# A change to a kernel

A Trainium2 kernel in raw Bass. Each change is traced through the code before it is run; then its result is given, and at the end why.

## The inputs

From the reference program:

~~~python
kernel_name = 'mk_conv_preact_d4_conv_nchw512_r2_067964'
~~~

The reference program's inputs, by name, type and shape:

~~~text
x: float32 [256, 256, 7, 7]
L0_conv_labels: int32 [256]
L0_conv_weight: float32 [42871, 256, 1, 1]
L0_conv_bias: float32 [42871]
L1_conv_w_qkv: float32 [768, 256, 1, 1]
L1_conv_w_dw: float32 [768, 1, 5, 5]
L1_conv_w_pw: float32 [768, 16, 1, 1]
L1_conv_w_proj: float32 [256, 512, 1, 1]
L1_conv_bn_gamma: float32 [256]
L1_conv_bn_beta: float32 [256]
L1_conv_bn_mean: float32 [256]
L1_conv_bn_var: float32 [256]
L2_conv_weight: float32 [1, 32, 1, 1]
L2_conv_bias: float32 [1, 32, 1, 1]
L2_conv_one: float32 [1, 32, 1]
L2_conv_zero: float32 [1, 32, 1]
L2_conv_theta: float32 [1, 2, 1, 1]
L2_conv_scale: float32 [1]
L3_conv_Wq: float32 [32, 256]
L3_conv_Wk: float32 [32, 256]
L3_conv_Wv: float32 [256, 256]
L3_conv_gamma: float32 [1]
~~~

## The kernel

This version passes the check below. Parts that the changes do not touch are left out, as marked.

~~~python
C = 256
HW = 7
S = HW * HW
NB = 16
YB = HW * NB
COLS = S * NB
HALF = COLS // 2
KT = C // 128
GS = 8
D = 16
MT = 6
TAPS = 5
PR = 2 * S
HC = 4
VC = 2 * D + 1
# ... lines 16 to 22 stand in the diff
    eng.sem_inc(met, 1)
def setup_phase(nc, bass, mybir, ins, W, n_classes):
    from contextlib import ExitStack
    f32, i32 = mybir.dt.float32, mybir.dt.int32
    ALU = mybir.AluOpType
    AX = mybir.AxisListType
    ctx = ExitStack()
    with ctx:
        def sb(name, shape, dt=f32):
            return ctx.enter_context(nc.sbuf_tensor(name, shape, dt))
        def ps(name, shape):
            return ctx.enter_context(nc.psum_tensor(name, shape, f32))
        def sem(name):
            return ctx.enter_context(nc.semaphore(name))
# ... lines 37 to 59 left out
        loaded, labels_in = sem("loaded"), sem("labels_in")
        step = sem("step_v")
        ranked, found, turned = sem("ranked"), sem("found"), sem("turned")
        first_ok, place_ok, index_ok = sem("first_ok"), sem("place_ok"), sem("index_ok")
        gathered = sem("gathered")
        bn_rooted, bn_eps = sem("bn_rooted"), sem("bn_eps")
        loads = [
            (W["w_qkv"][:, :, :], ins["w_qkv"]), (W["w_proj"][:, :, :], ins["w_proj"]),
            (W["wv"][:, :, :], ins["wv"]), (W["wqk"][:, :, :], ins["wqk"]),
            (W["mask8"][:, :], ins["c_mask8"]), (W["mask_vo"][:, :], ins["c_mask_vo"]),
# ... lines 70 to 79 left out
        def _(sp):
            sp.dma_start(lab_row_i[:, :], ins["labels"].partition_broadcast(128)).then_inc(labels_in, 16)
            sp.dma_start(lab_col_i[:, :], ins["labels_by_row"]).then_inc(labels_in, 16)
            for dst, src in loads:
                sp.dma_start(dst, src).then_inc(loaded, 16)
            sp.wait_ge(loaded, 16 * len(loads))
        @block.vector
        def _(v):
# ... lines 88 to 99 left out
            link(v.tensor_tensor(same[:, :, :], same[:, :, :], earlier[:, :, :], ALU.mult))
            link(v.tensor_reduce(dups[:, :], same[:, :, :], AX.X, ALU.add))
# ... lines 102 to 104 left out
            for t in range(KT):
                v.tensor_scalar(place[:, t, :], iota[:, :], rank[:, t:t + 1], first[:, t:t + 1],
                                ALU.is_equal, ALU.mult).then_inc(place_ok, 1)
            v.wait_ge(found, 1)
            link(v.tensor_copy(uniq[:, :], p_uniq[:, :]))
            link(v.tensor_scalar(negative[:, :], uniq[:, :], 0.0, float(n_classes), ALU.is_lt, ALU.mult))
            link(v.tensor_tensor(wrapped[:, :], uniq[:, :], negative[:, :], ALU.add))
# ... lines 112 to 114 left out
            link(v.tensor_tensor(W["bn_scale"][:, :], bn_std[:, :], bn[:, 0, :], ALU.mult))
            link(v.tensor_tensor(bn_t[:, :], bn[:, 2, :], W["bn_scale"][:, :], ALU.mult))
            link(v.tensor_tensor(W["bn_shift"][:, :], bn[:, 1, :], bn_t[:, :], ALU.subtract))
# ... lines 118 to 120 left out
        def _(pe):
            pe.wait_ge(first_ok, 1)
            for u in range(KT):
                for t in range(KT):
                    mm = pe.matmul(p_rank[:, u:u + 1], greater[:, t, 128 * u:128 * u + 128],
                                   first[:, t:t + 1], start=(t == 0), stop=(t == KT - 1))
            mm.then_inc(ranked, 1)
            pe.wait_ge(place_ok, KT)
            for u in range(KT):
                for t in range(KT):
                    mm = pe.matmul(p_uniq[:, u:u + 1], place[:, t, 128 * u:128 * u + 128],
                                   lab_col[:, t:t + 1], start=(t == 0), stop=(t == KT - 1))
            mm.then_inc(found, 1)
            pe.wait_ge(gathered, 64)
            for u in range(KT):
                for t in range(KT):
                    mm = pe.transpose(p_w[:, t, 128 * u:128 * u + 128],
                                      rows[:, u, 128 * t:128 * t + 128], W["ident"][:, :])
            mm.then_inc(turned, 1)
        @block.gpsimd
        def _(pool):
            pool.wait_ge(loaded, 16 * len(loads))
            pool.tensor_scalar(bn_t[:, :], bn[:, 3, :], 1e-5, None, ALU.add).then_inc(bn_eps, 1)
# ... lines 144 to 153 left out
def layer_one_phase(nc, bass, mybir, ins, W, dram, chunks):
# ... lines 155 to 158 left out
    AX = mybir.AxisListType
    ctx = ExitStack()
    qt, agg, xpart, x2_out = dram
    with ctx:
        def sb(name, shape):
            return ctx.enter_context(nc.sbuf_tensor(name, shape, f32))
        def ps(name):
            return ctx.enter_context(nc.psum_tensor(name, [128, 512], f32))
        def sem(name):
            return ctx.enter_context(nc.semaphore(name))
        TW = KT * COLS
# ... lines 170 to 175 stand in the diff
        agg_out = sb("agg_out", [128, 2, DB_CH, PR])
        pwbd = sb("pwbd", [128, MT, 128])
        o = sb("o", [128, 2, 2, COLS])
        qr = sb("qr", [128, 4, 2 * PR])
        kT = sb("kT", [PR, 2, 2, 128])
        vT = sb("vT", [PR, 2, 2, 2, HC, VC])
        vk = sb("vk", [128, 2, 2, 2, VO])
# ... lines 183 to 189 stand in the diff
        std = sb("std", [128, KT * NB])
        root = sb("root", [128, KT * NB])
        error = sb("error", [128, KT * NB])
        p_qkv = [ps("p_qkv0"), ps("p_qkv1")]
        p_turn, p_vk, p_out, p_dw = ps("p_turn"), ps("p_vk"), ps("p_out"), ps("p_dw")
        p_g = [ps("p_g0"), ps("p_g1")]
        out_of = p_out[:, :].rearrange("p (r n) -> p r n", r=2)
        turned_of = p_turn[:, :].rearrange("p (r n) -> p r n", r=2)
        def tiles(ap):
            return ap.rearrange("p (t n) -> p t n", n=COLS)
        xa = [tiles(half_a[:, 0:TW]), tiles(half_a[:, TW:2 * TW])]
        z = [tiles(half_a[:, 2 * TW:3 * TW]), tiles(z_odd[:, :])]
        y = tiles(half_a[:, 3 * TW:4 * TW])
        raw = half_b[0:PR, :].rearrange("r (e w n) -> r e w n", e=2, w=8)
        ag = [tiles(half_a[:, 0:MT * COLS]), tiles(half_b[:, 0:MT * COLS])]
        x_in = [sem("x_in0"), sem("x_in1")]
        xb_in = [sem("xb_in0"), sem("xb_in1")]
        xb_st = [sem("xb_st0"), sem("xb_st1")]
        raw_st = [sem("raw_st0"), sem("raw_st1")]
        qd_in = [sem("qd_in0"), sem("qd_in1")]
        tw_in = [sem("tw_in0"), sem("tw_in1")]
# ... lines 211 to 218 stand in the diff
        k_ok, v_ok = sem("k_ok"), sem("v_ok")
        vk_mm, vk_ev, out_mm, den_ok, rden_ok, on_ok = sem("vk_mm"), sem("vk_ev"), sem("out_mm"), sem("den_ok"), sem("rden_ok"), sem("on_ok")
        ot_mm, o_ev, xb_ok = sem("ot_mm"), sem("o_ev"), sem("xb_ok")
        dw_mm, dw_ev = sem("dw_mm"), sem("dw_ev")
        def by_image(ap):
            return ap.rearrange("p t (b s) -> p t b s", b=NB)
        def over_positions(ap):
            return ap.unsqueeze(3).to_broadcast([128, KT, NB, S])
        def wait(eng, s, count):
            if count > 0:
                eng.wait_ge(s, count)
        UN = 8
# ... lines 231 to 237 stand in the diff
            first, last = FILL_RANGE[F // FILLS]
            return first + (F % FILLS) * (last - first + 1) // FILLS
        fills = {}
        for F in range(2 * FILLS):
            fills.setdefault(step_of_fill(F), []).append(F)
# ... lines 243 to 281 stand in the diff
            wait(pe, qr_ok, G)
            wait(pe, o_ev, G - 3)
            for pr in range(2):
                mm = pe.transpose(p_turn[:, PR * pr:PR * pr + PR], raw[:, e, 2 * w2 + pr, 0:128], W["ident"][0:PR, 0:PR])
            mm.then_inc(q_mm, 1)
        def pe_pointwise(pe, G):
            c, e, w2 = (G - GA) // UN, G % UN // 4, G % 4
            if G == GA:
                pe.wait_ge(pw_in, 16)
# ... lines 291 to 300 stand in the diff
                w = 2 * w2 + pr
                for j in range(2):
                    m = 3 * e + 1 + j
# ... lines 304 to 309 stand in the diff
            pe.wait_ge(v_ok, 2 * (G + 1))
            wait(pe, vk_ev, 2 * G)
            for pr in range(2):
                for c in range(HC):
                    mm = pe.matmul(p_vk[32 * c:32 * c + 32, 2 * VC * pr:2 * VC * pr + 2 * VC],
                                   kT[:, G % 2, pr, 32 * c:32 * c + 32], vT[:, G % 2, pr, :, c, :],
                                   start=True, stop=True)
            mm.then_inc(vk_mm, 1)
        def pe_out(pe, G):
            pe.wait_ge(vk_ev, 2 * (G + 1))
            pe.wait_ge(qr_ok, G + 1)
            wait(pe, on_ok, G)
            for pr in range(2):
                for i in range(2):
                    at = PR * pr + S * i
                    mm = pe.matmul(out_of[64 * i:64 * i + S, pr, 0:VO], qr[:, G % 4, at:at + S], vk[:, G % 2, pr, i, :],
                                   start=True, stop=True)
            mm.then_inc(out_mm, 1)
        def pe_out_turn(pe, G):
            pe.wait_ge(on_ok, G + 1)
            wait(pe, o_ev, G)
            pe.wait_ge(qr_ok, min(G + 4, GT))
            for pr in range(2):
                mm = pe.transpose(turned_of[:, pr, 0:128], oN[:, G % 2, pr, :], W["ident"][:, :])
            mm.then_inc(ot_mm, 1)
        def pe_fill(pe, F):
            h, f = F // FILLS, F % FILLS
# ... lines 337 to 343 stand in the diff
            for s in range(3):
                for cp in range(2):
                    ch = DB_CH * 2 * (f // DB_FILLS) + DB_CH * cp + 3 * (f % DB_FILLS) + s
                    mm = pe.matmul(p_dw[NP * cp:NP * cp + NP, PR * s:PR * s + PR], qd[:, QB % 2, :, ch - QB_CH * qb],
                                   tw[:, SB % 2, :, 6 * (F % SB_FILLS) + 2 * s + cp, :], start=True, stop=True)
            mm.then_inc(dw_mm, 1)
        def pe_group(pe, what, n, k):
            i = turn[what, n, k]
# ... lines 352 to 362 stand in the diff
            else:
                m, h = k // 2, k % 2
                pe.wait_ge(o_ev, UN * (n + 1))
                q0 = 0 if n < chunks else 2
                for e in range(2):
                    mm = pe.matmul(bank[:, 0:HALF], W["w_proj"][:, q0 + e, 128 * m:128 * m + 128],
# ... lines 369 to 389 stand in the diff
            fill(0)
            if 0 <= g - 3 < GT:
                pe_out(pe, g - 3)
            pe_slot(pe, g, "b")
            fill(1)
            if 0 <= g - 4 < GT:
# ... lines 396 to 398 left out
        def v_k(v, G):
            e, w2 = G % UN // 4, G % 4
            v.wait_ge(raw_ev, 2 * G + 2)
            wait(v, vk_mm, G - 1)
            v.tensor_scalar(kT[:, G % 2, :, :], raw[:, e, 2 * w2:2 * w2 + 2, 128:256], 0.0, None, ALU.max).then_inc(k_ok, 1)
        def v_vk(v, G):
            v.wait_ge(vk_mm, G + 1)
            wait(v, out_mm, G - 1)
            dst = vk[:, G % 2, :, :, :].rearrange("p r i n -> p (r i) n")
            src = p_vk[:, 0:4 * VC].rearrange("p (k n) -> p k n", k=4)
            v.tensor_tensor(dst[:, :, 0:128].rearrange("p k (c n) -> p k c n", c=HC),
                            src[:, :, 0:2 * D].unsqueeze(2).to_broadcast([128, 4, HC, 2 * D]),
                            W["mask_vo"][:, 0:128].rearrange("p (c n) -> p c n", c=HC).unsqueeze(1).to_broadcast([128, 4, HC, 2 * D]),
                            ALU.mult).then_inc(vk_ev, 1)
            v.tensor_tensor(dst[:, :, 128:VO], src[:, :, 2 * D:VC].to_broadcast([128, 4, 8]),
                            W["mask_vo"][:, 128:VO].unsqueeze(1).to_broadcast([128, 4, 8]),
                            ALU.mult).then_inc(vk_ev, 1)
        def v_norm_out(v, G):
            v.wait_ge(out_mm, G + 1)
            v.tensor_scalar(den[:, :, :], out_of[:, :, 128:VO], 1e-15, None, ALU.add).then_inc(den_ok, 1)
# ... lines 419 to 422 left out
            v.tensor_tensor(oN[:, G % 2, :, :].rearrange("p r (h d) -> p r h d", h=8),
                            out_of[:, :, 0:128].rearrange("p r (h d) -> p r h d", h=8),
                            rden[:, :, :].unsqueeze(3).to_broadcast([128, 2, 8, D]), ALU.mult).then_inc(on_ok, 1)
        def group(key):
            return p_g[turn[key] % 2]
        def v_group(v, what, n, k):
            if what == "sum":
# ... lines 430 to 451 stand in the diff
                                ALU.mult, ALU.add).then_inc(pg_read, 1)
            elif what == "scale":
                at = 2 * n + k
                flat = rstd[:, :, :].rearrange("p t b -> p (t b)")
                v.wait_ge(std_ok, at + 1)
                v.reciprocal(root[:, :], std[:, :]).then_inc(guess_ok, 1)
                v.wait_ge(guess_ok, at + 1)
                v.tensor_tensor(error[:, :], root[:, :], var[:, :], ALU.mult).then_inc(error_ok, 1)
                v.wait_ge(error_ok, 2 * at + 1)
                v.scalar_tensor_tensor(error[:, :], error[:, :], -0.5, root[:, :], ALU.mult, ALU.mult).then_inc(error_ok, 1)
# ... lines 462 to 472 stand in the diff
                cols = xa[n % 2][:, m, HALF * h:HALF * h + HALF]
                v.scalar_tensor_tensor(cols, group(("l0", n, k))[:, 0:HALF], W["b_sub"][:, m:m + 1], cols,
                                       ALU.add, ALU.add).then_inc(pg_read, 1)
            else:
                m, h = k // 2, k % 2
                v.wait_ge(pg_mm, turn["proj", n, k] + 1)
                if k == 0:
                    if n < chunks:
                        v.wait_ge(xb_ok, 2 * (n + 1))
                    else:
                        v.wait_ge(xb_in[n % 2], 16 * ((n - chunks) // 2 + 1))
                cols = xb[:, n % 2, m, HALF * h:HALF * h + HALF]
# ... lines 485 to 494 stand in the diff
            v_slot(v, g, "a")
            if 0 <= g - 2 < GT:
                v_vk(v, g - 2)
            v_slot(v, g, "b")
# ... lines 499 to 514 stand in the diff
                a.activation(vT[:, G % 2, :, i, :, 0:2 * D], src.rearrange("r q (c n) -> r q c n", c=HC), ACT.Copy,
                             scale=W["image_of"][:, i:i + 1]).then_inc(v_ok, 1)
        def a_kv_of_agg(a, G):
            a.wait_ge(pw_mm, G - GA + 1)
            src = p_qkv[G % 2][0:PR, :].rearrange("r (q n) -> r q n", q=2)
            wait(a, vk_mm, G - 1)
            a.activation(kT[:, G % 2, :, :], src[:, :, 0:128], ACT.Relu)
            a_v(a, G, src[:, :, 128:256])
        def a_q(a, G):
            a.wait_ge(q_mm, G + 1)
            wait(a, out_mm, G - 3)
            a.activation(qr[:, G % 4, :], p_turn[:, 0:2 * PR], ACT.Relu).then_inc(qr_ok, 1)
        def a_fill(a, F):
            DB = F // DB_FILLS
            a.wait_ge(dw_mm, F + 1)
            if F % DB_FILLS == 0:
                wait(a, agg_st[DB % 2], 32 * (DB // 2))
            at = 3 * (F % DB_FILLS)
            a.activation(agg_out[:, DB % 2, at:at + 3, :].rearrange("p s n -> p (s n)"), p_dw[:, 0:3 * PR],
                         ACT.Copy).then_inc(dw_ev, 1)
        def a_out(a, G):
            P, e, w2 = G // UN, G % UN // 4, G % 4
            a.wait_ge(ot_mm, G + 1)
            if G % UN == 0 and P >= 2:
                a.wait_ge(pg_mm, turn["proj", P - 2, 3] + 1)
            a.activation(o[:, P % 2, e, 2 * PR * w2:2 * PR * w2 + 2 * PR].rearrange("p (r i s) -> p r i s", r=2, i=2),
# ... lines 541 to 553 stand in the diff
            wait(a, guess_ok, at)
            a.activation(std[:, :], var[:, :], ACT.Sqrt).then_inc(std_ok, 1)
        def a_residual(a, P):
            a.wait_ge(pg_read, turn["l0", P, 3] + 1)
            wait(a, xb_st[P % 2], 16 * (P // 2))
            for m in range(KT):
                a.activation(xb[:, P % 2, m, :], xa[P % 2][:, m, :], ACT.Identity,
                             bias=W["bn_shift"][:, m:m + 1]).then_inc(xb_ok, 1)
        def a_step(a, g):
            c, u = g // UN, g % UN
            def fill(slot):
                F = fill_in(g, slot)
# ... lines 566 to 577 stand in the diff
                a.wait_ge(raw_ev, 2 * G + 2)
# ... lines 579 to 584 stand in the diff
                a_out(a, g - 4)
# ... lines 586 to 592 stand in the diff
            sp.dma_start(xa[n % 2], ins["x"][n]).then_inc(x_in[n % 2], 16)
        def sp_store_raw(sp, c, e):
            sp.wait_ge(raw_ev, 16 * c + 8 * e + 8)
            h, w0 = c // (chunks // 2), UN * (c % (chunks // 2))
            sp.dma_start(qt[h][:, w0:w0 + UN, QKV * e:QKV * e + QKV], raw[:, e, :, :]).then_inc(raw_st[e], 16)
        def sp_load_part(sp, P):
            sp.wait_ge(xb_st[P % 2], 16 * (P // 2))
            sp.dma_start(xb[:, P % 2, :, :], xpart[P - chunks]).then_inc(xb_in[P % 2], 16)
        def sp_store_part(sp, P):
# ... lines 602 to 615 stand in the diff
            for i in range(2):
                for p0, p1 in ((0, S - 1), (S - 1, S)):
                    sp.dma_start(tw[S * i + p0:S * i + p1, SB % 2, i, :, :],
                                 ins["w_toep"][p0:p1, SB_CH * sb_:SB_CH * sb_ + SB_CH, :]).then_inc(tw_in[SB % 2], 16)
        def sp_store_agg(sp, DB):
            per = FILLS // DB_FILLS
            h, db = DB // per, DB % per
            sp.wait_ge(dw_ev, DB_FILLS * (DB + 1))
            for cp in range(2):
# ... lines 625 to 636 stand in the diff
                sp.wait_ge(qr_ok, GA)
                sp.wait_ge(k_ok, GA)
                for e in range(2):
# ... lines 640 to 673 stand in the diff
        block = ctx.enter_context(nc.Block())
        @block.sync
        def _(sp):
            for n in range(2):
                sp.dma_start(xa[n], ins["x"][n]).then_inc(x_in[n], 16)
            sp.dma_start(pwbd[:, :, :], ins["w_pw"]).then_inc(pw_in, 16)
# ... lines 680 to 682 left out
            for g in range(FIRST, LAST + 1):
                sp_step(sp, g)
            for b in range(2):
                sp.wait_ge(xb_st[b], 16 * chunks)
        @block.tensor
        def _(pe):
            pe.wait_ge(ones_ok, 5)
            for g in range(FIRST, LAST + 1):
                pe_step(pe, g)
        @block.vector
        def _(v):
# ... lines 694 to 699 left out
            for g in range(FIRST, LAST + 1):
                v_step(v, g)
        @block.scalar
        def _(a):
            for g in range(FIRST, LAST + 1):
# ... lines 705 to 708 left out
def gate_and_attention_phase(nc, bass, mybir, W, x2, out, ins, chunks):
# ... lines 710 to 713 left out
    AX = mybir.AxisListType
    ctx = ExitStack()
    G = C // GS
    GR = 2 * G
    BH = NB // 2
    with ctx:
        def sb(name, shape):
            return ctx.enter_context(nc.sbuf_tensor(name, shape, f32))
        def ps(name, shape):
            return ctx.enter_context(nc.psum_tensor(name, shape, f32))
        def sem(name):
            return ctx.enter_context(nc.semaphore(name))
        x2_in = sb("x2", [128, KT, COLS])
        x2_gate = sb("x2_gate", [128, KT, COLS])
        x3 = [sb("x3_0", [128, KT, COLS]), sb("x3_1", [128, KT, COLS]), sb("x3_2", [128, KT, COLS])]
        def normed(it, k):
            return x2_in if k == 0 else x3[it % 3]
        def scaled(it, k):
            return z2 if k == 0 else z3[it % 2]
        x4 = sb("x4", [128, KT, COLS])
        zc = [sb("zc2", [128, KT, COLS]), sb("zc3", [128, KT, COLS])]
        z2 = sb("z2", [128, KT, COLS])
        z3 = [sb("z3_0", [128, KT, COLS]), sb("z3_1", [128, KT, COLS])]
        sq = [sb("sq2", [128, KT, COLS]), sb("sq3", [128, KT, COLS])]
        stat = [sb("stat2", [128, KT * NB]), sb("stat3", [128, KT * NB])]
        mean = [sb("mean2", [128, KT, NB]), sb("mean3", [128, KT, NB])]
        var = [sb("var2", [128, KT * NB]), sb("var3", [128, KT * NB])]
        rstd = [sb("rstd2", [128, KT, NB]), sb("rstd3", [128, KT, NB])]
        prod = sb("prod", [128, KT, COLS])
        gapped = sb("gapped", [128, KT, COLS])
# ... lines 744 to 770 left out
        qv = sb("qv", [128, KT, NB])
        gapc = sb("gapc", [128, KT * NB])
        gapm = sb("gapm", [128, KT, NB])
# ... lines 774 to 777 left out
        f_sb = sb("f_sb", [G + 2, COLS])
        g_sb = sb("g_sb", [G + 2, COLS])
# ... lines 780 to 797 left out
        sems = {name: sem("p2_" + name) for name in names}
        def done(ins_, name):
            return ins_.then_inc(sems[name], 1)
        def wait(eng, name, count):
            if not isinstance(count, int) or count > 0:
                eng.wait_ge(sems[name], count)
        def by_image(ap):
            return ap.rearrange("p t (b s) -> p t b s", b=NB)
        def over_positions(ap):
            return ap.unsqueeze(3).to_broadcast([128, KT, NB, S])
# ... lines 808 to 820 left out
        def v_sum(v, it, k):
# ... lines 822 to 826 left out
            done(v.tensor_reduce(stat[k][:, :], by_image(normed(it, k)[:, :, :]), AX.X, ALU.add), f"sum{k + 2}")
        def v_mean(v, it, k):
            wait(v, f"g_mm{k + 2}", 2 * it + 1)
            wait(v, f"centred{k + 2}", it)
            done(v.tensor_scalar(mean[k][:, :, :].rearrange("p t b -> p (t b)"), p_wide[:, k, 0:KT * NB],
                                 1.0 / (GS * S), None, ALU.mult), f"mean{k + 2}")
        def v_centre(v, it, k):
            wait(v, f"mean{k + 2}", it + 1)
            wait(v, f"z{k + 2}", it)
            done(v.tensor_tensor(by_image(zc[k][:, :, :]), by_image(normed(it, k)[:, :, :]),
                                 over_positions(mean[k][:, :, :]), ALU.subtract), f"centred{k + 2}")
            if k == 0:
                wait(v, "gapm", it)
                done(v.scalar_tensor_tensor(gapc[:, :], stat[0][:, :], 1.0 / S,
                                            mean[0][:, :, :].rearrange("p t b -> p (t b)"),
                                            ALU.mult, ALU.subtract), "gapc")
        def v_square_sum(v, it, k):
            wait(v, f"squared{k + 2}", it + 1)
            if k == 0:
                wait(v, "gapc", it + 1)
            done(v.tensor_reduce(stat[k][:, :], by_image(sq[k][:, :, :]), AX.X, ALU.add), f"sum{k + 2}")
        def v_var(v, it, k):
            wait(v, f"g_mm{k + 2}", 2 * it + 2)
            done(v.tensor_scalar(var[k][:, :], p_wide[:, k, 0:KT * NB], 1.0 / (GS * S), 1e-5,
                                 ALU.mult, ALU.add), f"var{k + 2}")
        def v_scale(v, it, k):
# ... lines 853 to 857 left out
            done(v.tensor_tensor(by_image(scaled(it, k)[:, :, :]), by_image(zc[k][:, :, :]),
                                 over_positions(rstd[k][:, :, :]), ALU.mult), f"z{k + 2}")
# ... lines 860 to 862 left out
        def v_gap(v, it):
# ... lines 864 to 866 left out
            done(v.tensor_tensor(gapm[:, :, :].rearrange("p t b -> p (t b)"), gapc[:, :],
                                 rstd[0][:, :, :].rearrange("p t b -> p (t b)"), ALU.mult), "gapm")
        def v_hot(v, it):
            wait(v, "s_ev", it + 1)
            v_then(v, it, v.tensor_reduce(best[:, :], g_image(s_sb[:, :]), AX.X, ALU.max), "best")
# ... lines 872 to 874 left out
            v_then(v, it, v.tensor_tensor(hot[:, :], hot[:, :], countdown[:, :], ALU.mult), "counted")
            v_then(v, it, v.tensor_reduce(last[:, :], g_image(hot[:, :]), AX.X, ALU.max), "last")
            done(v.tensor_tensor(g_image(hot_exact[:, :]), g_image(hot[:, :]), g_over(last[:, :]),
                                 ALU.is_equal), "hot")
        def v_dist(v, it):
            v_then(v, it, v.tensor_scalar(idx[:, :], last[:, :], -1.0, float(S), ALU.mult, ALU.add), "idx")
            for r in range(1, HW):
                if r == 1:
                    i = v.tensor_scalar(row[:, :], idx[:, :], float(HW * r), None, ALU.is_ge)
                else:
                    i = v.scalar_tensor_tensor(row[:, :], idx[:, :], float(HW * r), row[:, :], ALU.is_ge, ALU.add)
                done(i, "row")
                wait(v, "row", (HW - 1) * it + r)
            v_then(v, it, v.scalar_tensor_tensor(col[:, :], row[:, :], -float(HW), idx[:, :],
                                                 ALU.mult, ALU.add), "col")
            for k, at in enumerate((row, col)):
                done(v.tensor_tensor(dist[:, k, :].rearrange("g (b y) -> g b y", b=BH),
                                     ruler[:, :].rearrange("g (b y) -> g b y", b=BH),
                                     at[:, :].unsqueeze(2).to_broadcast([GR, BH, HW]), ALU.subtract), "apart")
            wait(v, "apart", 2 * it + 2)
            for k in range(2):
                done(v.tensor_scalar(dist[:, k, :], dist[:, k, :], W["theta"][:, k:k + 1], None, ALU.mult), "dist")
        def v_picked(v, it):
            for t in range(KT):
                wait(v, "hot_mm", 2 * it + t + 1)
                done(v.tensor_tensor(by_half(prod[:, t, :]), by_half(z2[:, t, :]), rows_by_half(t),
                                     ALU.mult), "picked")
            wait(v, "picked", 2 * it + 2)
            v_then(v, it, v.tensor_reduce(qv[:, :, :], by_image(prod[:, :, :]), AX.X, ALU.add), "qv")
            done(v.tensor_tensor(by_image(prod[:, :, :]), by_image(z2[:, :, :]),
                                 over_positions(qv[:, :, :]), ALU.mult), "prod")
# ... lines 906 to 995 left out
        def pe_stat(pe, it, k, n):
            wait(pe, f"sum{k + 2}", 2 * it + n + 1)
            if n == 1:
                wait(pe, f"mean{k + 2}", it + 1)
            else:
                wait(pe, f"var{k + 2}", it)
# ... lines 1002 to 1007 left out
        def pe_group_sum(pe, src, name):
            for t in range(KT):
                for i in range(2):
                    mm = pe.matmul(p_group[G * i:G * i + G, 0, 0:HALF], sel[:, t, :], by_half(src[:, t, :])[:, i],
                                   start=(t == 0), stop=(t == KT - 1))
            done(mm, name)
        def pe_spread(pe, sel_rows, src, t, name):
            for i in range(2):
                mm = pe.matmul(p_rows[t][:, i, 0:HALF], sel_rows[G * i:G * i + G, t, :],
# ... lines 1017 to 1041 left out
        def pe_fg(pe, it):
            wait(pe, "z3", it + 1)
            wait(pe, "x4_ok", 2 * it - 1)
            for t in range(KT):
                for h in range(2):
                    mm = pe.matmul(p_a[2 * G * h:2 * G * h + 2 * G, 0, 0:HALF], W["wqk"][:, t, :],
                                   z3[it % 2][:, t, HALF * h:HALF * h + HALF], start=(t == 0), stop=(t == KT - 1))
            done(mm, "fg_mm")
        def pe_scores(pe, it):
            wait(pe, "fg_ev", 4 * it + 4)
            for h in range(2):
                for q in range(4):
                    f, g = (two_images(t[:, :], 4 * h + q) for t in (f_sb, g_sb))
                    mm = pe.matmul(p_a[0:PR, h, PR * q:PR * q + PR], g, f, start=True, stop=True)
                done(mm, "score_mm")
        def pe_hh(pe, it, n):
# ... lines 1058 to 1062 left out
            for q in range(2):
                for t in range(KT):
                    mm = pe.matmul(p_b[0:PR, n % 2, C * q:C * q + C], two_images(z3[it % 2][:, t, :], 2 * n + q),
                                   W["wv"][:, t, :], start=(t == 0), stop=(t == KT - 1))
                done(mm, "hh_mm")
        def pe_turn(pe, it):
            wait(pe, "probs", it + 1)
            for h in range(2):
                wait(pe, "hh_ev", 4 * it + 3 + h)
                for q in range(4):
                    mm = pe.transpose(p_b[0:PR, h, PR * q:PR * q + PR], sc[:, h, q, :], W["ident"][0:PR, 0:PR])
                done(mm, "bt_mm")
        def pe_out(pe, it, m):
            for h in range(2):
# ... lines 1077 to 1079 left out
                for q in range(4):
                    mm = pe.matmul((p_a, p_b)[m][:, h, PR * q:PR * q + PR],
# ... lines 1082 to 1112 left out
        def a_square(a, it, k):
            wait(a, f"centred{k + 2}", it + 1)
            done(a.activation(sq[k][:, :, :], zc[k][:, :, :], ACT.Square), f"squared{k + 2}")
# ... lines 1116 to 1118 left out
        def a_gap(a, it):
            wait(a, "gap_mm", it + 1)
            done(a.activation(gap_sim[:, :], p_group[0:GR, 0, 0:HALF], ACT.Copy,
                              scale=W["g_par"][:, 2:3]), "gap_ev")
# ... lines 1123 to 1176 left out
        def g_root(g, it, k):
            wait(g, f"var{k + 2}", it + 1)
# ... lines 1179 to 1226 left out
        def _(sp):
            for dst, src in loads:
                sp.dma_start(dst, src).then_inc(sems["consts"], 16)
            bodies(sp, sp_body)
            sp.wait_ge(sems["stored"], 16 * chunks)
# ... lines 1232 to 1256 left out
def program(nc, ins, out, chunks, n_classes):
# ... lines 1258 to 1262 left out
    xpart = nc.dram_tensor("x1_scratch", (chunks, 128, KT, COLS), f32, kind="Internal").ap()
    qt = nc.dram_tensor("qkv_scratch", (2, PR, NP, 3 * C), f32, kind="Internal").ap()
    agg = nc.dram_tensor("agg_scratch", (2, NP, 3 * C, PR), f32, kind="Internal").ap()
    ctx = ExitStack()
    with ctx:
        W = {}
# ... lines 1269 to 1274 left out
        ):
            W[name] = ctx.enter_context(nc.sbuf_tensor(name, shape, f32))
# ... lines 1277 to 1301 left out
def kernel(x, L0_conv_labels, L0_conv_weight, L0_conv_bias, L1_conv_w_qkv, L1_conv_w_dw, L1_conv_w_pw,
# ... lines 1303 to 1311 left out
    chunks = x.shape[0] // NB
# ... lines 1313 to 1320 left out
    w_qkv = heads(wq).reshape(3 * C, KT, 128).transpose(2, 1, 0)
    w_pw = heads(np.asarray(L1_conv_w_pw).reshape(3 * C, D)).reshape(MT, 8, D, D)
    pwbd = np.zeros((8, D, MT, 8, D), np.float32)
# ... lines 1324 to 1327 left out
    f, slot, cp = np.ogrid[0:C // 2, 0:3, 0:2]
# ... lines 1329 to 1359 left out
~~~

## The check

Each version is built for the chip and then run in the instruction-level simulator with its race detector on. The run must end, and the outputs must be finite and agree with the reference within bounds. A version can fail by a data race, a semaphore race, a deadlock, NaN or inf, wrong values, a read of memory that it has not written, or a refusal by the build. The simulator fills memory that was never written with NaN and refuses most reads of bytes that still belong to an earlier tile.

## Change 1, to the kernel above

~~~diff
--- before.py
+++ after.py
@@ -16,7 +16,8 @@
 VO = 128 + 8
 QKV = 3 * 128
 NP = 64
-QB_FILLS, SB_FILLS, DB_FILLS = 16, 4, 8
+QB_FILLS, SB_FILLS, DB_FILLS = 16, 4, 4
+QD_PARTS = 4
 QB_CH, SB_CH, DB_CH = 6 * QB_FILLS, 6 * SB_FILLS, 3 * DB_FILLS
 BIG = 1e30
 def settle(eng, met):
@@ -170,6 +171,7 @@
         half_a = sb("half_a", [128, 4 * TW])
         half_b = sb("half_b", [128, 2 * 8 * QKV])
         z_odd = sb("z_odd", [128, TW])
+        sq = sb("sq", [128, KT, COLS])
         xb = sb("xb", [128, 2, KT, COLS])
         qd = sb("qd", [PR, 2, NP, QB_CH])
         tw = sb("tw", [PR, 2, 2, SB_CH, S])
@@ -183,7 +185,7 @@
         rden = sb("rden", [128, 2, 8])
         den = sb("den", [128, 2, 8])
         oN = sb("oN", [128, 2, 2, 128])
-        stat = sb("stat", [128, KT * NB])
+        stat = sb("stat", [128, 2, KT * NB])
         mean = sb("mean", [128, KT, NB])
         var = sb("var", [128, KT * NB])
         rstd = sb("rstd", [128, KT, NB])
@@ -211,8 +213,9 @@
         agg_st = [sem("agg_st0"), sem("agg_st1")]
         ag_in = [sem("ag_in0"), sem("ag_in1")]
         pw_in, ones_ok, blank_ok = sem("pw_in"), sem("ones_ok"), sem("blank_ok")
-        summed, mean_ok, centred, squared = sem("summed"), sem("mean_ok"), sem("centred"), sem("squared")
-        rstd_ok, scaled = sem("rstd_ok"), sem("scaled")
+        summed = [sem("summed0"), sem("summed1")]
+        centred, squared = [sem("centred0"), sem("centred1")], [sem("squared0"), sem("squared1")]
+        rstd_ok, scaled = sem("rstd_ok"), [sem("scaled0"), sem("scaled1")]
         std_ok, guess_ok, error_ok = sem("std_ok"), sem("guess_ok"), sem("error_ok")
         pg_mm, pg_read = sem("pg_mm"), sem("pg_read")
         qkv_mm, raw_ev, q_mm, qr_ok, pw_mm = sem("qkv_mm"), sem("raw_ev"), sem("q_mm"), sem("qr_ok"), sem("pw_mm")
@@ -231,7 +234,7 @@
         GA = UN * chunks
         GT = 2 * GA
         NP2 = 2 * chunks
-        FIRST, LAST = -UN - 1, GT + UN
+        FIRST, LAST = -UN - 3, GT + UN + 1
         FILLS = 3 * C // 6
         FILL_RANGE = ((GA // 2 + 4, GA - 6), (GA + 5, GA + 48))
         def step_of_fill(F):
@@ -243,39 +246,36 @@
         def fill_in(g, slot):
             mine = fills.get(g, [])
             return mine[slot] if slot < len(mine) else None
-        PE_AT = {(1, "b"): [("stat", 1)], (2, "c"): [("l0", 0)], (3, "a"): [("l0", 1)], (3, "b"): [("l0", 2)],
-                 (3, "c"): [("l0", 3)], (4, "b"): [("stat", 2)], (5, "a"): [("proj", 0)], (5, "c"): [("proj", 1)],
-                 (6, "a"): [("stat", 3)], (6, "b"): [("proj", 2)], (7, "a"): [("proj", 3)], (7, "c"): [("stat", 0)]}
-        V_AT = {(0, "a"): [("centre", 0)], (1, "a"): [("square_sum", 0)], (1, "c"): [("var", 0)], (2, "b"): [("scale", 0)],
-                (3, "a"): [("l0", 0)], (3, "b"): [("l0", 1)], (3, "c"): [("l0", 2)], (4, "a"): [("l0", 3), ("sum", 1)],
-                (4, "c"): [("centre", 1)], (5, "b"): [("proj", 0)], (5, "c"): [("square_sum", 1)],
-                (6, "a"): [("proj", 1)], (6, "b"): [("var", 1)], (6, "c"): [("proj", 2)],
-                (7, "a"): [("scale", 1)], (7, "b"): [("proj", 3), ("sum", 0)]}
-        def chunk_for(g, what, k):
-            c, u = g // UN, g % UN
-            if what == "proj":
-                return c - 1 if 0 <= c - 1 < NP2 else None
-            ahead = (what, k) in (("sum", 0), ("stat", 0))
-            n = c + 2 if ahead else c + 1
-            return n if 0 <= n < chunks else None
+        PE_AT = {(0, "a"): [("stat", 1, 1)], (1, "c"): [("l0", 0, 1)], (2, "a"): [("l0", 1, 1)], (2, "b"): [("l0", 2, 1)],
+                 (3, "a"): [("l0", 3, 1)], (4, "b"): [("stat", 2, 1)], (4, "c"): [("proj", 0, -1)],
+                 (6, "a"): [("stat", 3, 1), ("stat", 0, 2)], (6, "b"): [("proj", 1, -1)], (6, "c"): [("proj", 2, -1)],
+                 (7, "b"): [("proj", 3, -1)]}
+        V_AT = {(0, "a"): [("proj", 3, -2)], (0, "b"): [("var", 0, 1)], (1, "a"): [("scale", 0, 1)],
+                (2, "a"): [("l0", 0, 1)], (2, "b"): [("l0", 1, 1)], (3, "a"): [("l0", 2, 1)],
+                (3, "c"): [("l0", 3, 1), ("sum", 1, 1)], (4, "c"): [("centre", 1, 1)],
+                (5, "b"): [("proj", 0, -1), ("sum", 0, 2)], (5, "c"): [("square_sum", 1, 1)],
+                (6, "b"): [("var", 1, 1), ("centre", 0, 2)], (6, "c"): [("proj", 1, -1)],
+                (7, "a"): [("scale", 1, 1)], (7, "b"): [("proj", 2, -1)], (7, "c"): [("square_sum", 0, 2)]}
+        def due(table, g, slot):
+            for what, k, ahead in table.get((g % UN, slot), ()):
+                n = g // UN + ahead
+                if 0 <= n < (NP2 if what == "proj" else chunks):
+                    yield what, n, k
         turn = {}
         for g in range(FIRST, LAST + 1):
             for slot in "abc":
-                for what, k in PE_AT.get((g % UN, slot), ()):
-                    n = chunk_for(g, what, k)
-                    if n is not None:
-                        turn[what, n, k] = len(turn)
-        def pe_qkv(pe, g):
+                for key in due(PE_AT, g, slot):
+                    turn[key] = len(turn)
+        def pe_qkv(pe, g, r):
             c, e, w2 = g // UN, g % UN // 4, g % 4
-            if g % UN == 0:
-                pe.wait_ge(scaled, 2 * c + 2)
-            for r in range(2):
-                n, w = 2 * g + r, 2 * w2 + r
-                wait(pe, raw_ev, n - 1)
-                for t in range(KT):
-                    mm = pe.matmul(p_qkv[r][0:PR, 0:QKV], z[c % 2][:, t, PR * w:PR * w + PR],
-                                   W["w_qkv"][:, t, QKV * e:QKV * e + QKV], start=(t == 0), stop=(t == KT - 1))
-                mm.then_inc(qkv_mm, 1)
+            n, w = 2 * g + r, 2 * w2 + r
+            if n % (2 * UN) == 0:
+                pe.wait_ge(scaled[1], c + 1)
+            wait(pe, raw_ev, n - 1)
+            for t in range(KT):
+                mm = pe.matmul(p_qkv[r][0:PR, 0:QKV], z[c % 2][:, t, PR * w:PR * w + PR],
+                               W["w_qkv"][:, t, QKV * e:QKV * e + QKV], start=(t == 0), stop=(t == KT - 1))
+            mm.then_inc(qkv_mm, 1)
         def pe_q_turn(pe, G):
             e, w2 = G % UN // 4, G % 4
             pe.wait_ge(raw_ev, 2 * G + 2)
@@ -291,10 +291,6 @@
                 pe.wait_ge(raw_ev, 2 * GA)
             if G % UN == 0:
                 pe.wait_ge(ag_in[c % 2], 16 * MT * (c // 2 + 1))
-            pe.wait_ge(qr_ok, G)
-            pe.wait_ge(o_ev, G - 3)
-            pe.matmul(p_turn[:, 0:2 * PR], pwbd[:, 3 * e, :], ag[c % 2][:, 3 * e, 2 * PR * w2:2 * PR * w2 + 2 * PR],
-                      start=True, stop=True).then_inc(q_mm, 1)
             if G >= GA + 2:
                 pe.wait_ge(v_ok, 2 * (G - 1))
             for pr in range(2):
@@ -304,6 +300,10 @@
                     mm = pe.matmul(p_qkv[G % 2][0:PR, 256 * pr + 128 * j:256 * pr + 128 * j + 128],
                                    ag[c % 2][:, m, PR * w:PR * w + PR], pwbd[:, m, :], start=True, stop=True)
             mm.then_inc(pw_mm, 1)
+            pe.wait_ge(qr_ok, G)
+            pe.wait_ge(o_ev, G - 3)
+            pe.matmul(p_turn[:, 0:2 * PR], pwbd[:, 3 * e, :], ag[c % 2][:, 3 * e, 2 * PR * w2:2 * PR * w2 + 2 * PR],
+                      start=True, stop=True).then_inc(q_mm, 1)
         def pe_vk(pe, G):
             if G < GA:
                 pe.wait_ge(k_ok, G + 1)
@@ -337,7 +337,7 @@
             qb = f // QB_FILLS
             QB, SB = F // QB_FILLS, F // SB_FILLS
             if F % QB_FILLS == 0:
-                pe.wait_ge(qd_in[QB % 2], 16 * (QB // 2 + 1))
+                pe.wait_ge(qd_in[QB % 2], 16 * QD_PARTS * (QB // 2 + 1))
             if F % SB_FILLS == 0:
                 pe.wait_ge(tw_in[SB % 2], 64 * (SB // 2 + 1))
             wait(pe, dw_ev, F)
@@ -352,11 +352,11 @@
             bank = p_g[i % 2]
             wait(pe, pg_read, i - 1)
             if what == "stat":
-                pe.wait_ge(summed, 4 * n + k + 1)
-                mm = pe.matmul(bank[:, 0:KT * NB], W["mask8"][:, :], stat[:, :], start=True, stop=True)
+                pe.wait_ge(summed[k // 2], 2 * n + k % 2 + 1)
+                mm = pe.matmul(bank[:, 0:KT * NB], W["mask8"][:, :], stat[:, k // 2, :], start=True, stop=True)
             elif what == "l0":
                 m, h = k // 2, k % 2
-                pe.wait_ge(scaled, 2 * n + 1)
+                pe.wait_ge(scaled[0], n + 1)
                 for t in range(KT):
                     mm = pe.matmul(bank[:, 0:HALF], W["w_sub"][:, t, 128 * m:128 * m + 128],
                                    y[:, t, HALF * h:HALF * h + HALF], start=(t == 0), stop=(t == KT - 1))
@@ -369,21 +369,21 @@
                                    o[:, n % 2, e, HALF * h:HALF * h + HALF], start=(e == 0), stop=(e == 1))
             mm.then_inc(pg_mm, 1)
         def pe_slot(pe, g, slot):
-            for what, k in PE_AT.get((g % UN, slot), ()):
-                n = chunk_for(g, what, k)
-                if n is not None:
-                    pe_group(pe, what, n, k)
+            for what, n, k in due(PE_AT, g, slot):
+                pe_group(pe, what, n, k)
         def pe_step(pe, g):
             def fill(slot):
                 F = fill_in(g, slot)
                 if F is not None:
                     pe_fill(pe, F)
+            if 0 <= g < GA:
+                pe_qkv(pe, g, 0)
             if 0 <= g - 1 < GA:
                 pe_q_turn(pe, g - 1)
             elif GA <= g - 1 < GT:
                 pe_pointwise(pe, g - 1)
             if 0 <= g < GA:
-                pe_qkv(pe, g)
+                pe_qkv(pe, g, 1)
             pe_slot(pe, g, "a")
             if 0 <= g - 2 < GT:
                 pe_vk(pe, g - 2)
@@ -430,22 +430,30 @@
                 if k == 0:
                     v.wait_ge(x_in[n % 2], 16 * (n // 2 + 1))
                     if n > 0:
-                        v.wait_ge(pg_mm, turn["stat", n - 1, 3] + 1)
+                        v.wait_ge(pg_mm, turn["stat", n - 1, 1] + 1)
                 else:
                     v.wait_ge(pg_read, turn["l0", n, 3] + 1)
-                v.tensor_reduce(stat[:, :], by_image(xa[n % 2]), AX.X, ALU.add).then_inc(summed, 1)
+                    if n > 0:
+                        v.wait_ge(pg_mm, turn["stat", n - 1, 3] + 1)
+                v.tensor_reduce(stat[:, k, :], by_image(xa[n % 2]), AX.X, ALU.add).then_inc(summed[k], 1)
             elif what == "centre":
                 v.wait_ge(pg_mm, turn["stat", n, 2 * k] + 1)
                 v.tensor_scalar(mean[:, :, :].rearrange("p t b -> p (t b)"), group(("stat", n, 2 * k))[:, 0:KT * NB],
                                 1.0 / (GS * S), None, ALU.mult).then_inc(pg_read, 1)
                 v.wait_ge(pg_read, turn["stat", n, 2 * k] + 1)
-                dst = y if k == 0 else z[n % 2]
+                if k == 0:
+                    dst = y
+                    if n > 0:
+                        v.wait_ge(pg_mm, turn["l0", n - 1, 3] + 1)
+                else:
+                    dst = z[n % 2]
+                    wait(v, qkv_mm, 16 * (n - 1))
                 v.tensor_tensor(by_image(dst), by_image(xa[n % 2]), over_positions(mean[:, :, :]),
-                                ALU.subtract).then_inc(centred, 1)
+                                ALU.subtract).then_inc(centred[k], 1)
             elif what == "square_sum":
-                v.wait_ge(squared, 2 * n + k + 1)
-                src = z[n % 2] if k == 0 else y
-                v.tensor_reduce(stat[:, :], by_image(src), AX.X, ALU.add).then_inc(summed, 1)
+                v.wait_ge(squared[k], n + 1)
+                v.wait_ge(pg_mm, turn["stat", n, 2 * k] + 1)
+                v.tensor_reduce(stat[:, k, :], by_image(sq[:, :, :]), AX.X, ALU.add).then_inc(summed[k], 1)
             elif what == "var":
                 v.wait_ge(pg_mm, turn["stat", n, 2 * k + 1] + 1)
                 v.tensor_scalar(var[:, :], group(("stat", n, 2 * k + 1))[:, 0:KT * NB], 1.0 / (GS * S), 1e-5,
@@ -462,11 +470,10 @@
                 v.wait_ge(error_ok, 2 * at + 2)
                 v.scalar_tensor_tensor(flat, error[:, :], 1.5, root[:, :], ALU.add, ALU.mult).then_inc(rstd_ok, 1)
                 v.wait_ge(rstd_ok, at + 1)
-                if k == 1:
-                    v.wait_ge(squared, 2 * n + 2)
+                v.wait_ge(squared[k], n + 1)
                 dst = y if k == 0 else z[n % 2]
                 v.tensor_tensor(by_image(dst), by_image(dst), over_positions(rstd[:, :, :]),
-                                ALU.mult).then_inc(scaled, 1)
+                                ALU.mult).then_inc(scaled[k], 1)
             elif what == "l0":
                 m, h = k // 2, k % 2
                 v.wait_ge(pg_mm, turn["l0", n, k] + 1)
@@ -485,10 +492,8 @@
                 v.scalar_tensor_tensor(cols, group(("proj", n, k))[:, 0:HALF], W["bn_scale"][:, m:m + 1], cols,
                                        ALU.mult, ALU.add).then_inc(pg_read, 1)
         def v_slot(v, g, slot):
-            for what, k in V_AT.get((g % UN, slot), ()):
-                n = chunk_for(g, what, k)
-                if n is not None:
-                    v_group(v, what, n, k)
+            for what, n, k in due(V_AT, g, slot):
+                v_group(v, what, n, k)
         def v_step(v, g):
             if 0 <= g - 1 < GA:
                 v_k(v, g - 1)
@@ -499,16 +504,14 @@
             if 0 <= g - 3 < GT:
                 v_norm_out(v, g - 3)
             v_slot(v, g, "c")
-        def a_raw(a, g):
-            e, w2 = g % UN // 4, g % 4
-            for r in range(2):
-                n, w = 2 * g + r, 2 * w2 + r
-                a.wait_ge(qkv_mm, n + 1)
-                if w == 0:
-                    wait(a, raw_st[e], 16 * (g // UN))
-                    wait(a, k_ok, g - 4)
-                    wait(a, q_mm, g - 4)
-                a.activation(raw[:, e, w, :], p_qkv[r][0:PR, 0:QKV], ACT.Copy).then_inc(raw_ev, 1)
+        def a_raw(a, g, r):
+            e, w = g % UN // 4, 2 * (g % 4) + r
+            a.wait_ge(qkv_mm, 2 * g + r + 1)
+            if w == 0:
+                wait(a, raw_st[e], 16 * (g // UN))
+                wait(a, k_ok, g - 4)
+                wait(a, q_mm, g - 4)
+            a.activation(raw[:, e, w, :], p_qkv[r][0:PR, 0:QKV], ACT.Copy).then_inc(raw_ev, 1)
         def a_v(a, G, src):
             wait(a, vk_mm, G - 1)
             for i in range(2):
@@ -541,13 +544,12 @@
                          turned_of[:, :, 0:128].rearrange("p r (i s) -> p r i s", i=2)[:, :, :, 0:S],
                          ACT.Copy).then_inc(o_ev, 1)
         def a_square(a, n, k):
-            a.wait_ge(centred, 2 * n + k + 1)
-            if k == 0:
-                wait(a, qkv_mm, 16 * (n - 1))
-                a.activation(z[n % 2], y, ACT.Square).then_inc(squared, 1)
-            else:
-                a.wait_ge(pg_mm, turn["l0", n, 3] + 1)
-                a.activation(y, z[n % 2], ACT.Square).then_inc(squared, 1)
+            a.wait_ge(centred[k], n + 1)
+            if k == 1:
+                a.wait_ge(summed[0], 2 * n + 2)
+            elif n > 0:
+                a.wait_ge(summed[1], 2 * n)
+            a.activation(sq[:, :, :], y if k == 0 else z[n % 2], ACT.Square).then_inc(squared[k], 1)
         def a_root(a, n, k):
             at = 2 * n + k
             a.wait_ge(pg_read, turn["stat", n, 2 * k + 1] + 1)
@@ -566,12 +568,12 @@
                 if F is not None:
                     a_fill(a, F)
             G = g - 1
-            if 0 <= G < GT:
+            if 0 <= g < GA:
+                a_raw(a, g, 0)
+            if 0 <= G < GA:
                 a_q(a, G)
             if 0 <= g < GA:
-                a_raw(a, g)
-            if u == 0 and 0 <= c + 1 < chunks:
-                a_square(a, c + 1, 0)
+                a_raw(a, g, 1)
             if u == 5 and 0 <= c + 1 < chunks:
                 a_square(a, c + 1, 1)
             if 0 <= G < GA:
@@ -579,6 +581,7 @@
                 a_v(a, G, raw[:, G % UN // 4, 2 * (G % 4):2 * (G % 4) + 2, 256:384])
             elif GA <= G < GT:
                 a_kv_of_agg(a, G)
+                a_q(a, G)
             fill(0)
             fill(1)
             if 0 <= g - 4 < GT:
@@ -586,7 +589,9 @@
             fill(2)
             if u == 2 and 0 <= c < chunks:
                 a_residual(a, c)
-            if u in (1, 6) and 0 <= c + 1 < chunks:
+            if u == 6 and 0 <= c + 2 < chunks:
+                a_square(a, c + 2, 0)
+            if u in (0, 6) and 0 <= c + 1 < chunks:
                 a_root(a, c + 1, u // 6)
         def sp_load_x(sp, n):
             wait(sp, xb_ok, 2 * (n - 1))
@@ -602,14 +607,16 @@
             sp.wait_ge(pg_read, turn["proj", P, 3] + 1)
             dst = xpart[P] if P < chunks else x2_out[P - chunks]
             sp.dma_start(dst, xb[:, P % 2, :, :]).then_inc(xb_st[P % 2], 16)
-        def sp_load_qd(sp, QB):
+        def sp_load_qd(sp, QB, part):
             per = FILLS // QB_FILLS
             h, qb = QB // per, QB % per
-            if qb == 0:
+            if qb == 0 and part == 0:
                 for e in range(2):
                     sp.wait_ge(raw_st[e], 16 * (chunks // 2) * (h + 1))
-            wait(sp, dw_mm, QB_FILLS * (QB - 1))
-            sp.dma_start(qd[:, QB % 2, :, :], qt[h][:, :, QB_CH * qb:QB_CH * qb + QB_CH]).then_inc(qd_in[QB % 2], 16)
+            if part == 0:
+                wait(sp, dw_mm, QB_FILLS * (QB - 1))
+            w0, w1 = NP // QD_PARTS * part, NP // QD_PARTS * (part + 1)
+            sp.dma_start(qd[:, QB % 2, w0:w1, :], qt[h][:, w0:w1, QB_CH * qb:QB_CH * qb + QB_CH]).then_inc(qd_in[QB % 2], 16)
         def sp_load_tw(sp, SB):
             sb_ = SB % (FILLS // SB_FILLS)
             wait(sp, dw_mm, SB_FILLS * (SB - 1))
@@ -625,12 +632,14 @@
                 at = DB_CH * (2 * db + cp)
                 sp.dma_start(agg[h][:, at:at + DB_CH, :],
                              agg_out[NP * cp:NP * cp + NP, DB % 2, :, :]).then_inc(agg_st[DB % 2], 16)
-        def sp_load_agg(sp, c):
+        def sp_load_agg(sp, c, m):
             h, w0 = c // (chunks // 2), UN * (c % (chunks // 2))
-            if w0 == 0:
+            if w0 == 0 and m == 0:
                 for b in range(2):
                     sp.wait_ge(agg_st[b], 32 * (FILLS // DB_FILLS // 2) * (h + 1))
-            if c == 0:
+            if m > 0:
+                pass
+            elif c == 0:
                 sp.wait_ge(raw_ev, 2 * (GA - UN) + 2)
                 sp.wait_ge(xb_ok, 2 * chunks)
             elif c == 1:
@@ -640,34 +649,35 @@
                     sp.wait_ge(raw_st[e], 16 * chunks)
             else:
                 sp.wait_ge(pw_mm, UN * (c - 1))
-            for m in range(MT):
-                sp.dma_start(ag[c % 2][:, m, :].rearrange("p (w n) -> p w n", w=UN),
-                             agg[h][w0:w0 + UN, 128 * m:128 * m + 128, :].rearrange("w p n -> p w n")
-                             ).then_inc(ag_in[c % 2], 16)
+            sp.dma_start(ag[c % 2][:, m, :].rearrange("p (w n) -> p w n", w=UN),
+                         agg[h][w0:w0 + UN, 128 * m:128 * m + 128, :].rearrange("w p n -> p w n")
+                         ).then_inc(ag_in[c % 2], 16)
         def sp_step(sp, g):
             c, u = g // UN, g % UN
             if g % 4 == 0 and 4 <= g <= GA:
                 sp_store_raw(sp, (g - 4) // UN, (g - 4) // 4 % 2)
-            if u == 0 and 0 <= c - 2 < NP2:
+            if u == 1 and 0 <= c - 2 < NP2:
                 sp_store_part(sp, c - 2)
             if u == 2 and chunks <= c < NP2:
                 sp_load_part(sp, c)
             if u == 3 and 0 <= c and c + 2 < chunks:
                 sp_load_x(sp, c + 2)
             if g == GA - 3:
-                sp_load_agg(sp, 0)
-            if u == 1 and 1 <= c - chunks + 1 < chunks:
-                sp_load_agg(sp, c - chunks + 1)
+                for m in range(MT):
+                    sp_load_agg(sp, 0, m)
+            if 1 <= u <= MT and 1 <= c - chunks + 1 < chunks:
+                sp_load_agg(sp, c - chunks + 1, u - 1)
             for F in fills.get(g, ()):
                 if F % SB_FILLS == 0 and F // SB_FILLS + 1 < 2 * FILLS // SB_FILLS and F > 0:
                     sp_load_tw(sp, F // SB_FILLS + 1)
                 QB = F // QB_FILLS + 1
-                if F % QB_FILLS == 0 and F > 0 and QB < 2 * FILLS // QB_FILLS and QB % (FILLS // QB_FILLS) > 1:
-                    sp_load_qd(sp, QB)
+                if F % (QB_FILLS // QD_PARTS) == 0 and QB % (FILLS // QB_FILLS) > 1:
+                    sp_load_qd(sp, QB, F % QB_FILLS * QD_PARTS // QB_FILLS)
             for h in range(2):
                 if g == (h + 1) * GA // 2 + 1:
                     for QB in range(2):
-                        sp_load_qd(sp, h * FILLS // QB_FILLS + QB)
+                        for part in range(QD_PARTS):
+                            sp_load_qd(sp, h * FILLS // QB_FILLS + QB, part)
             for F in fills.get(g - 1, ()):
                 if F % DB_FILLS == DB_FILLS - 1:
                     sp_store_agg(sp, F // DB_FILLS)
~~~

### Trace

1. Hunks in order.
   - Constants: `DB_FILLS` 8→4 (`DB_CH` 24→12), `QD_PARTS = 4`.
   - `sq` added; `stat` gains an axis.
   - `summed`, `centred`, `squared` and `scaled` become pairs; `mean_ok` goes.
   - `FIRST, LAST` widen.
   - `PE_AT`/`V_AT` are rewritten with an offset, and `due` replaces `chunk_for`.
   - `pe_qkv` and `a_raw` are split by `r`.
   - In `pe_pointwise` the q matmul moves behind the `pw_mm` increment.
   - `pe_fill` waits for four qd parts.
   - stat/centre/square_sum/scale waits change.
   - `a_q` moves behind `a_kv_of_agg` for the second pass.
   - The squares and roots move to other steps.
   - SP: qd is loaded in parts, agg is loaded one `m` per step except chunk 0, and `sp_store_part` moves to u=1.

2. Sizes. `sq` adds 2·784·4 = 6272 B per partition and `stat` adds 128 B. `agg_out` shrinks from 2·24·98·4 = 18816 to 9408 B. The net is smaller. `qt` holds NP=64 windows of two images per half, so 256 images and `chunks` = 16, GA=128, GT=256, FILLS=128.

3. Does the fill indexing stay consistent? ch = 24·(f//4)+12·cp+3·(f%4)+s. Fills 0..15 give 0..95, and fills 16..31 give 96..191, matching `QB_CH`=96. The host packing behind `f, slot, cp = np.ogrid` is left out and is not guessed at. `agg_st` reaches 32·16 per half and parity, which is `32 * (FILLS // DB_FILLS // 2) * (h + 1)`.

4. Can the smaller `agg_out` buffering hang ACT? `a_fill(F)` with F%4==0 needs the store of the group ending at F-5. With three fills per step, the worst case puts F-5 in step g-1, and its store ends SP step g. SP's earlier waits in step g reach only work of step g-1 or earlier slots: `sp_store_part` at u=1 needs V's proj 3 at u=0, and `sp_load_x` at u=3 needs the residual of u=2. It does not close a cycle.

5. qd parts. For F=16, 20, 24, 28, QB=2 and the parts are 0..3. Part 0 waits `dw_mm` ≥ 16, which frees buffer 0. PE waits 16·4·(QB//2+1) = 128 for QB=2, the sum of two full loads. F=240 gives QB=16, and 16%8=0 excludes it. F=0 gives QB=1, also excluded. The counts agree.

6. p_g order. PE per period: stat1, l0 0..3, stat2, proj0, stat3, stat0, proj1, proj2, proj3. V reads: var0, l0 0..3, centre1, proj0, var1, centre0, proj1, proj2, then proj3 at the next (0,"a") before var0 at (0,"b"). The orders match, so `wait(pe, pg_read, i - 1)` guards the right bank. The tightest case is PE proj1 at 6b needing var1 at V 6b. That needs only stat3 of PE 6a and `pe_vk`, so it proceeds.

7. First and last trips. FIRST=-11 is c=-2, u=5: sum0 for n=0. Then stat0 and centre0 at -10, the square in ACT at u=6, and square_sum at -9. `proj 3` of P=31 is read by V at 264, and its store falls at SP step 265 = LAST. The range suffices.

8. `sq` reuse: square 1 of n waits `summed[0]` ≥ 2n+2, the finished reduction of square 0. Square 0 of n waits `summed[1]` ≥ 2n. `y` is rewritten only after `turn["l0", n - 1, 3]`, and `z[n % 2]` after `qkv_mm` 16(n-1). `stat[:, k, :]` is rewritten after the matmul that reads it. `squared[k]` precedes the in-place scale. These hold.

9. Split qkv: PE at g does qkv(g,0), turn(g-1), qkv(g,1). qkv(g,1) needs `raw_ev` ≥ 2g, which came from step g-1. ACT does raw(g,0), q(g-1), raw(g,1). No cycle appears.

10. The moved q matmul: do all readers of `ag` still finish before it is reloaded? `sp_load_agg(c')` waits `sp.wait_ge(pw_mm, UN * (c - 1))`, only at m=0. The previous tenant of `ag[c'%2]` is chunk c'-2, whose last pair is G = GA+8(c'-1)-1. Its `mm.then_inc(pw_mm, 1)` brings the count to exactly 8(c'-1). After that, PE runs `pe.matmul(p_turn..., ag[c % 2][:, 3 * e, 2 * PR * w2:...])`. Here e=1 and w2=3, so it reads plane m=3, columns 588..783. Before the change this matmul preceded the increment, and in-order matmul completion, as the Trainium skill's TensorE page states, covered it. Now the wait does not.

11. Does another wait order the m=3 load? Plane 3 is issued at u=4 of SP step 8c+4, with c=c'+15, under `if m > 0: pass`. The q matmul in question belongs to PE step 8c.
    - While fills run, `sp_load_tw` and `sp_store_agg` wait on `dw_mm`/`dw_ev` of later PE work, which can order it.
    - The last fill, 255, is at step 133+43=176. SP step 177 waits `dw_ev` 256, which covers c=22 (G=175).
    - Take c=23, c'=8, G=183: PE step 184 increments `pw_mm` to 56, then waits `qr_ok` ≥ 183 and `o_ev` ≥ 180, then issues q on `ag[0]` plane 3.

12. SP steps 185..188 for that trip:
    - u=1: `sp_store_part(21)` waits `pg_read` of proj(21,3). V reads it at 184 slot "a", from PE step 183 slot "b", so it comes before the q matmul.
    - `agg_st` is already met, and `pw_mm` ≥ 56 is met before q.
    - u=2: `sp_load_part(23)` waits `xb_st` of that same store, then m=1.
    - u=3: m=2 with no wait, since c+2 < chunks is false.
    - u=4: m=3 with no wait.

    No semaphore carries completion of q(183) to SP. The DMA writes all 784 columns of plane 3 while the matmul may still read 588..783. `qr_ok` of 184 is not awaited by SP. The same gap repeats for c'=9..15.

13. Is plane 0 exposed as well? q with e=0 uses w2 up to 3 at G=8c-5, followed by pointwise increments of later pairs, so `pw_mm` covers it. Only plane 3 is open.

14. `a_q` after `a_kv_of_agg`: `a_kv_of_agg` needs `pw_mm` and `vk_mm` G-1 from the previous PE step. PE's q needs `qr_ok` G and `o_ev` G-3, both from ACT step g-1. This does not hang.

15. Weighing: schedules, counts and space close, so the run should proceed into the second pass. There, from c'=8, the load of `ag[c%2]` plane 3 is unordered with the q matmul that now follows the `pw_mm` increment. Timing would usually let the matmul finish first, so wrong values are less likely than a report from the race detector. The forecast is a data race on SBUF.

Verdict before the run: it fails with a data race (chance of passing: 8 in 100).

### Result

The version failed with a data race.

~~~text
RaceCondition: Single-core race (core 0)
WRITE(half_a) without proper synchronization with prior op READ(half_a) which is PE instruction #5504, but this WRITE is only synchronized with PE instructions through #5503. The current op is SDMA packets on HWDGE queue of SP (qSPDynamicHW) engines 0,1,2,3,4,5,6,7,8,9,10,11,12,13,14,15 (#594 on engine 0).
Prior Instruction I-9732 :  PE Matmult wait:S[o_ev]>=180 out=[dt.float32@p_turn_set:[[512, 128], [1, 196]]] in=[dt.float32@half_a_set+2940:[[6272, 128], [1, 196]], dt.float32@pwbd_set+384:[[768, 128], [1, 128]]] start_tensor_calc=True stop_tensor_calc=True tile_size=(128, 128) tile_position=(0, 0)  update:S[q_mm]++1
Current Instruction I-987 :  SP DMACopy out=[dt.float32@half_a_set+2352:[[6272, 128], [98, 8], [1, 98]]] in=[dt.float32@agg_scratch_set+4854528:[[98, 128], [75264, 8], [1, 98]]] queue=qSPDynamicHW mode=Copy oob_is_err=True cce_op=AluOpType.bypass single_packet=False ant_dge_precooked=True  update:S[ag_in0]+=16
~~~

## Trying a fix

Steps 10 to 12 found this: PE #5504, waiting `o_ev` >= 180, is the q matmul of G=183, reading from +2940; the load at +2352 is plane 3, ordered only through #5503. SP can wait for that matmul's own `q_mm` increment, keeping `pe_pointwise` reordered.

~~~diff
--- before.py
+++ after.py
@@ -649,5 +649,5 @@
                     sp.wait_ge(raw_st[e], 16 * chunks)
             else:
-                sp.wait_ge(pw_mm, UN * (c - 1))
+                sp.wait_ge(q_mm, GA + UN * (c - 1))
             sp.dma_start(ag[c % 2][:, m, :].rearrange("p (w n) -> p w n", w=UN),
                          agg[h][w0:w0 + UN, 128 * m:128 * m + 128, :].rearrange("w p n -> p w n")
~~~

`q_mm` rises once per G, so GA + 8(c-1) means the old tenant's last q matmul, and every PE read before it, is complete. At c=8 that is 184, set in PE step 184, before SP step 185, and it needs only `qr_ok` and `o_ev` of earlier ACT steps, so no cycle closes. The m > 0 loads follow on SP. What remains is a fault later in the run, or the left-out host packing under the new `DB_FILLS`. Chance of passing: 85 in 100.

The patched version passed the check.

The run confirms that the `q_mm` count clears the race, and the check then finds no second fault; the patched version was not run on a chip. It is a cure, and `pe_pointwise` keeps its new order. The forecast's "needs only `qr_ok` and `o_ev`" is too narrow: `pe.wait_ge(v_ok, 2 * (G - 1))` also precedes on PE, again met by an earlier ACT step. The host packing it left open rested on left-out lines.

## Why change 1 failed

Before the change the q matmul stood ahead of the `pw_mm` increment, and matmuls complete in program order, so the count covered its read. The deciding rule is the message's, and the Trainium skill's architecture overview agrees: engines order only through semaphores, and unsynchronised access to the same memory is a real hazard. A chip could therefore feed q from overwritten data; how often that would happen was not measured.

The trace in hindsight. The forecast was right. Step 10 decided it, by finding the reader left behind the increment, and step 12 settled it, by showing that SP steps 185 to 188 gain no later PE wait. Step 14 needs one precision: only `vk_mm` G-1 comes from an earlier PE step, while the `pw_mm` count for G comes from `pe_pointwise` of G in the same step, ahead of q, so there is still no hang. Step 1 says too much of the squares and roots: only square 0 and root 0 move, while square 1 keeps u=5 and root 1 keeps u=6. Step 3 set aside left-out host packing, and step 15's "Timing would usually let the matmul finish first" is a guess. The patched version changes only this wait and passes, which also supports the closures on fills, bank turns, `sq` reuse and hangs in steps 3 to 9 and 14.

To carry over. When a matmul is moved behind another matmul's semaphore increment, check each write, by a DMA or an engine, that waits on that count before overwriting an operand: that count no longer covers the moved read. Where no other wait orders the two, wait on a count that covers the last reader.
